# A change to a kernel

A Trainium2 kernel in raw Bass. Each change is traced through the code before it is run; then its result is given, and at the end why.

## The inputs

The reference program's inputs, by name, type and shape:

~~~text
x: float32 [32, 128, 512]
ctx_2048: float32 [32, 128, 512]
L0_attn_Wq: float32 [512, 512]
L0_attn_Wk: float32 [512, 512]
L0_attn_Wv: float32 [512, 512]
L0_attn_Wo: float32 [512, 512]
L0_xattn_gamma: float32 []
L0_ffn_w1: float32 [2048, 512]
L0_ffn_b1: float32 [2048]
L0_ffn_ln_g: float32 [2048]
L0_ffn_ln_b: float32 [2048]
L0_ffn_w2: float32 [512, 2048]
L0_ffn_b2: float32 [512]
~~~

## The kernel

This version passes the check below. Parts that the changes do not touch are left out, as marked.

~~~python
from contextlib import ExitStack
import concourse.bass as bass
import numpy as np
from concourse import mybir
F32 = mybir.dt.float32
F32R = mybir.dt.float32r
BF16 = mybir.dt.bfloat16
I16 = mybir.dt.int16
ALU = mybir.AluOpType
ACT = mybir.ActivationFunctionType
AX = mybir.AxisListType
P = 128
S = 128
D = 512
KC = D // P
NH = 16
DH = D // NH
HPC = P // DH
XH = 8
XD = S // XH
F = 2048
FC = F // P
EPS = 1e-5
MASKED = -1e30
PARTS = 2
X_BANDS = ((0, 0, 1), (1, 0, 2))
C_BANDS = ((0, 0, 2), (2, 0, 1))
STACK = 3 * XD
ROWS = STACK + PARTS
HALF = P // 2
ROUND = 12582912.0
LOW = 16384.0
def rows(ap, b, n=P):
    return ap[bass.ds(b * n, n), :]
def later(b):
    return not (isinstance(b, int) and b == 0)
def pipeline(eng, NB, depth, step, also=None):
    for t in range(depth + 1):
        step(t, lambda k: k <= t)
        if also:
            also(t)
    for t in range(depth + 1, NB):
        step(t, lambda k: True)
    for t in range(NB, NB + depth):
        step(t, lambda k: t - k < NB)
def self_attention(nc, ctx, tiles, NB, t_in, scratch, w_stage, w_abs, spare, psum, sems):
    def sb(name, shape, dt=F32):
        return tiles.enter_context(nc.sbuf_tensor("a_" + name, shape, dt))
    def sem(name):
        return ctx.enter_context(nc.semaphore("a_" + name))
    stage = [w_stage[:, n * F:(n + 1) * F].rearrange("p (c n) -> p c n", c=KC) for n in range(4)]
    magnitude = spare[:, :, :].rearrange("p b q -> p (b q)")
    w_hi = sb("w_hi", [P, KC, 3 * D], F32R)
    w_lo = sb("w_lo", [P, KC, 3 * D], F32R)
    wo_hi = sb("wo_hi", [P, KC, D], F32R)
    wo_lo = sb("wo_lo", [P, KC, D], F32R)
    ident = sb("ident", [P, P])
    ident_b = sb("ident_b", [P, P], BF16)
    mask = sb("mask", [P, P], BF16)
    barred = sb("barred", [P, P])
    cos = sb("cos", [P, DH])
    sin = sb("sin", [P, DH])
    xT = sb("xT", [P, D])
    xT_hi = sb("xT_hi", [P, KC, P], F32R)
    xT_lo = sb("xT_lo", [P, KC, P], F32R)
    x = sb("x", [P, D])
    q_raw = sb("q_raw", [P, D])
    q_sin = sb("q_sin", [P, D])
    q_rot = sb("q_rot", [P, D])
    k_sin = sb("k_sin", [P, D])
    k_cos = sb("k_cos", [P, D])
    k_rot = sb("k_rot", [P, D])
    v = sb("v", [P, KC, HPC, DH])
    qT = sb("qT", [P, KC, P])
    kT = sb("kT", [P, KC, P])
    neg_max = sb("neg_max", [P, HPC, KC])
    prob = sb("prob", [P, HPC, KC, P])
    probT = sb("probT", [P, HPC, KC, P])
    den = sb("den", [P, HPC, KC])
    rden = sb("rden", [P, HPC, KC])
    oT_hi = sb("oT_hi", [P, KC, P], F32R)
    oT_lo = sb("oT_lo", [P, KC, P], F32R)
    x1_sum = sb("x1_sum", [P, D])
    bn = sb("bn", [P, 6])
    mv = sb("mv", [P, 2])
    vare = sb("vare", [P, 1])
    neg_half = sb("neg_half", [P, 1])
    rstd = sb("rstd", [P, 1])
    x1 = sb("x1", [P, D])
    x1_part = sb("x1_part", [P, PARTS, D], F32R)
    c_in = sb("c_in", [P, D])
    c_part = sb("c_part", [P, PARTS, D], F32R)
    wide, (v_ps, q_ps, k_ps), o_ps = psum
    s_ps = [wide[:, j, :] for j in range(HPC)]
    w_ld = [sem(f"w_ld{n}") for n in range(4)]
    const_ld = sem("const_ld")
    barred_done = sem("barred_done")
    w_hi_done = sem("w_hi_done")
    w_lo_done = sem("w_lo_done")
    pool_const = sem("pool_const")
    xT_ld = sem("xT_ld")
    x_ld = sem("x_ld")
    c_ld = sem("c_ld")
    x1_st = sems["x1_st"]
    part_st = sems["part_st"]
    cpart_st = sems["cpart_st"]
    xT_hi_done = sem("xT_hi_done")
    xT_split = sem("xT_split")
    q_proj = sem("q_proj")
    k_proj = sem("k_proj")
    v_proj = sem("v_proj")
    q_raw_done = sem("q_raw_done")
    v_done = sem("v_done")
    q_rope = sem("q_rope")
    k_rope = sem("k_rope")
    q_tr = sem("q_tr")
    k_tr = sem("k_tr")
    qT_done = sem("qT_done")
    kT_done = sem("kT_done")
    score_done = [sem(f"score_done{j}") for j in range(HPC)]
    max_done = sem("max_done")
    exp_done = sem("exp_done")
    prob_tr = sem("prob_tr")
    pT_act = sem("pT_act")
    rden_done = sem("rden_done")
    norm_done = sem("norm_done")
    av_done = sem("av_done")
    oT_hi_done = sem("oT_hi_done")
    oT_lo_done = sem("oT_lo_done")
    out_done = sem("out_done")
    sum_done = sems["sum_done"]
    stat_done = sem("stat_done")
    rstd_done = sem("rstd_done")
    x1_done = sem("x1_done")
    ffn_ld = sem("ffn_ld")
    ffn_summed = sem("ffn_summed")
    x1_split = sem("x1_split")
    c_split = sem("c_split")
    pool_passed = sem("pool_passed")
    dve_passed = sem("dve_passed")
    CONSTS = 5
    def sync(sp, begin):
        def load_weight(n, w):
            sp.dma_start(stage[n][:, :, :], t_in[w]).then_inc(w_ld[n], 16)
        def step(t, on):
            if on(0):
                if later(t):
                    sp.wait_ge(xT_split, t)
                sp.dma_start(xT[:, :], rows(t_in["xT"], t)).then_inc(xT_ld, 16)
            if on(1):
                b = t - 1
                if later(b):
                    sp.wait_ge(c_split, 2 * b)
                sp.dma_start(c_in[:, :], rows(t_in["ctx"], b)).then_inc(c_ld, 16)
            if on(5):
                b = t - 5
                sp.wait_ge(x1_split, 2 * b + 2)
                for j in range(PARTS):
                    dst = scratch["x_part"][bass.ds(b * PARTS * P + j * P, P), :]
                    sp.dma_start(dst.rearrange("(d h) q -> h d q", h=XH), x1_part[:, j, :].bitcast(F32)).then_inc(
                        part_st, 16)
            if on(2):
                b = t - 2
                if later(b):
                    sp.wait_ge(sum_done, b)
                sp.dma_start(x[:, :], rows(t_in["x"], b)).then_inc(x_ld, 16)
                sp.wait_ge(c_split, 2 * b + 2)
                for j in range(PARTS):
                    dst = scratch["c_part"][bass.ds(b * PARTS * P + j * P, P), :]
                    sp.dma_start(dst.rearrange("(d h) q -> h d q", h=XH), c_part[:, j, :].bitcast(F32)).then_inc(
                        cpart_st, 16)
            if on(4):
                b = t - 4
                sp.wait_ge(x1_done, b + 1)
                sp.dma_start(rows(scratch["x1"], b), x1[:, :]).then_inc(x1_st, 16)
        load_weight(0, "wqT")
        step(0, lambda k: k == 0)
        for c, d in ((ident[:, :], t_in["ident"]), (ident_b[:, :], t_in["ident_b"]), (cos[:, :], t_in["cos"]),
                     (sin[:, :], t_in["sin"])):
            sp.dma_start(c, d).then_inc(const_ld, 16)
        sp.dma_start(mask[:, :], t_in["mask"]).then_inc(const_ld, 16)
        load_weight(1, "wkT")
        load_weight(2, "wvT")
        load_weight(3, "woT")
        def load_ffn(i):
            if i < KC:
                sp.wait_ge(w_lo_done, i + 1)
            else:
                sp.wait_ge(ffn_summed, 2 * (i - KC + 1))
            cols = slice(i % KC * F, (i % KC + 1) * F)
            sp.dma_start(w_stage[:, cols], t_in["w2T" if i < KC else "w1T"][:, cols]).then_inc(ffn_ld, 16)
        for t in range(1, 2 * KC + 2):
            step(t, lambda k: k <= t)
            if t > 1:
                load_ffn(t - 2)
        for t in range(2 * KC + 2, NB):
            step(t, lambda k: True)
        for t in range(NB, NB + 5):
            begin(t - NB)
            step(t, lambda k: t - k < NB)
    def gpsimd(pool, begin):
        pool.memset(neg_half[:, :], -0.5).then_inc(pool_const, 1)
        def copy(out, in_):
            pool.sem_inc(pool_passed, 1)
            return pool.tensor_scalar(out, in_, 1.0, 0.0, ALU.mult, ALU.add)
        def split_xT(b):
            pool.wait_ge(xT_ld, 16 * b + 16)
            if later(b):
                pool.wait_ge(q_proj, b)
                pool.wait_ge(k_proj, b)
                pool.wait_ge(v_proj, b)
            copy(xT_hi[:, :, :], xT[:, :].rearrange("p (c n) -> p c n", c=KC)).then_inc(xT_hi_done, 1)
            pool.wait_ge(xT_hi_done, b + 1)
            pool.tensor_tensor(xT_lo[:, :, :], xT[:, :].rearrange("p (c n) -> p c n", c=KC),
                               xT_hi[:, :, :].bitcast(F32), ALU.subtract).then_inc(xT_split, 1)
        def rope_q(b):
            pool.wait_ge(q_raw_done, b + 1)
            if later(b):
                pool.wait_ge(q_tr, b)
            q3 = q_raw[:, :].rearrange("p (h d) -> p h d", h=NH)
            s3 = q_sin[:, :].rearrange("p (h d) -> p h d", h=NH)
            r3 = q_rot[:, :].rearrange("p (h d) -> p h d", h=NH)
            for e in range(2):
                pool.tensor_tensor(s3[:, :, e:DH:2], q3[:, :, 1 - e:DH:2],
                                   sin[:, e:DH:2].unsqueeze(1).broadcast_to([P, NH, DH // 2]),
                                   ALU.mult).then_inc(q_rope, 1)
            pool.tensor_tensor(r3, q3, cos[:, :].unsqueeze(1).broadcast_to([P, NH, DH]),
                               ALU.mult).then_inc(q_rope, 1)
            pool.wait_ge(q_rope, 4 * b + 3)
            pool.tensor_tensor(q_rot[:, :], q_rot[:, :], q_sin[:, :], ALU.add).then_inc(q_rope, 1)
        def split2(src, part, s, b):
            copy(part[:, 0, :], src).then_inc(s, 1)
            pool.wait_ge(s, 2 * b + 1)
            pool.tensor_tensor(part[:, 1, :], src, part[:, 0, :].bitcast(F32), ALU.subtract).then_inc(s, 1)
        def power(b):
            pool.wait_ge(stat_done, 3 * b + 3)
            if later(b):
                pool.wait_ge(x1_done, b)
            pool.tensor_tensor(rstd[:, :], vare[:, :], neg_half[:, :], ALU.pow).then_inc(rstd_done, 1)
        def split_x1(b):
            pool.wait_ge(x1_done, b + 1)
            if later(b):
                pool.wait_ge(part_st, 16 * PARTS * b)
            split2(x1[:, :], x1_part, x1_split, b)
        def split_ctx(b):
            pool.wait_ge(c_ld, 16 * b + 16)
            if later(b):
                pool.wait_ge(cpart_st, 16 * PARTS * b)
            split2(c_in[:, :], c_part, c_split, b)
        def step(t, on):
            if on(1):
                rope_q(t - 1)
            if on(2):
                split_ctx(t - 2)
            if on(0):
                split_xT(t)
            if on(4):
                split_x1(t - 4)
            if on(3):
                power(t - 3)
        pool.wait_ge(pool_const, 1)
        pool.wait_ge(const_ld, 16 * CONSTS)
        for t in range(NB + 2):
            step(t, lambda k: 0 <= t - k < NB)
        begin(0)
        step(NB + 2, lambda k: k > 2)
        begin(1)
        step(NB + 3, lambda k: k > 3)
    def scalar(act):
        act.wait_ge(const_ld, 16 * CONSTS)
        act.activation(barred[:, :], mask[:, :], ACT.Copy, scale=-1.0).then_inc(barred_done, 1)
        for n in range(4):
            act.wait_ge(w_ld[n], 16)
            dst = w_hi[:, :, n * D:(n + 1) * D] if n < 3 else wo_hi[:, :, :]
            act.activation(dst, stage[n][:, :, :], ACT.Copy).then_inc(w_hi_done, 1)
        def query(b):
            act.wait_ge(q_proj, b + 1)
            if later(b):
                act.wait_ge(q_rope, 4 * b)
            act.activation(q_raw[:, :], q_ps[:, :], ACT.Copy,
                           scale=float(-1.0 / np.sqrt(np.float32(DH)))).then_inc(q_raw_done, 1)
        def values(b):
            act.wait_ge(v_proj, b + 1)
            if later(b):
                act.wait_ge(av_done, b)
            act.activation(v[:, :, :, :].rearrange("p c j d -> p (c j d)"), v_ps[:, :], ACT.Copy).then_inc(
                v_done, 1)
        def q_transposed(b):
            act.wait_ge(q_tr, b + 1)
            if later(b):
                for j in range(HPC):
                    act.wait_ge(score_done[j], b)
            act.activation(qT[:, :, :], q_ps[:, :].rearrange("p (c n) -> p c n", c=KC), ACT.Copy).then_inc(
                qT_done, 1)
        def k_transposed(b):
            act.wait_ge(k_tr, b + 1)
            act.activation(kT[:, :, :], k_ps[:, :].rearrange("p (c n) -> p c n", c=KC), ACT.Copy).then_inc(
                kT_done, 1)
        def exponentials(b, j):
            act.wait_ge(max_done, 4 * b + j + 1)
            for c in range(KC):
                last = act.activation(prob[:, j, c, :], prob[:, j, c, :], ACT.Exp, scale=-1.0,
                                      bias=neg_max[:, j, c:c + 1], accum_out=den[:, j, c:c + 1])
            last.then_inc(exp_done, 1)
        def prob_transposed(b, j):
            act.wait_ge(prob_tr, 4 * b + j + 1)
            if later(b):
                act.wait_ge(av_done, b)
            act.activation(probT[:, j, :, :], s_ps[j][:, :].rearrange("p (c n) -> p c n", c=KC), ACT.Copy).then_inc(
                pT_act, 1)
        def out_high(b):
            act.wait_ge(av_done, b + 1)
            if later(b):
                act.wait_ge(out_done, b)
            act.activation(oT_hi[:, :, :], o_ps[:, :].rearrange("p (c n) -> p c n", c=KC), ACT.Copy).then_inc(
                oT_hi_done, 1)
        def step(t, on):
            if on(1):
                values(t - 1)
                exponentials(t - 1, 0)
                exponentials(t - 1, 1)
            if on(0):
                query(t)
            if on(1):
                exponentials(t - 1, 2)
                exponentials(t - 1, 3)
            if on(2):
                out_high(t - 2)
            if on(0):
                k_transposed(t)
            if on(1):
                prob_transposed(t - 1, 0)
                prob_transposed(t - 1, 1)
            if on(0):
                q_transposed(t)
            if on(1):
                prob_transposed(t - 1, 2)
                prob_transposed(t - 1, 3)
        def sum_ffn(t):
            if 3 <= t < 2 * KC + 3:
                i = t - 3
                m, c = (1, i) if i < KC else (0, i - KC)
                act.wait_ge(ffn_ld, 16 * (i + 1))
                for half in range(2):
                    at = c * F + half * F // 2
                    if 2 * i + half > 0:
                        act.wait_ge(ffn_summed, 2 * i + half)
                    act.activation(magnitude, w_stage[:, at:at + F // 2], ACT.Abs,
                                   accum_out=w_abs[:, m, 2 * c + half:2 * c + half + 1]).then_inc(ffn_summed, 1)
        for t in range(2 * KC + 3):
            step(t, lambda k: k <= t)
            sum_ffn(t)
        for t in range(2 * KC + 3, NB):
            step(t, lambda k: True)
        for t in range(NB, NB + 2):
            step(t, lambda k: t - k < NB)
    def vector(dve, begin):
        dve.wait_ge(barred_done, 1)
        for n in range(4):
            dve.wait_ge(w_hi_done, n + 1)
            hi, lo = ((w_hi[:, :, n * D:(n + 1) * D], w_lo[:, :, n * D:(n + 1) * D]) if n < 3
                      else (wo_hi[:, :, :], wo_lo[:, :, :]))
            dve.tensor_tensor(lo, stage[n][:, :, :], hi.bitcast(F32), ALU.subtract).then_inc(w_lo_done, 1)
        def rope_k(b):
            dve.wait_ge(k_proj, b + 1)
            if later(b):
                dve.wait_ge(k_tr, b)
            k3 = k_ps[:, :].rearrange("p (h d) -> p h d", h=NH)
            s3 = k_sin[:, :].rearrange("p (h d) -> p h d", h=NH)
            c3 = k_cos[:, :].rearrange("p (h d) -> p h d", h=NH)
            for e in range(2):
                dve.tensor_tensor(s3[:, :, e:DH:2], k3[:, :, 1 - e:DH:2],
                                  sin[:, e:DH:2].unsqueeze(1).broadcast_to([P, NH, DH // 2]),
                                  ALU.mult).then_inc(k_rope, 1)
            dve.tensor_tensor(c3, k3, cos[:, :].unsqueeze(1).broadcast_to([P, NH, DH]),
                              ALU.mult).then_inc(k_rope, 1)
            dve.wait_ge(k_rope, 4 * b + 3)
            dve.tensor_tensor(k_rot[:, :], k_cos[:, :], k_sin[:, :], ALU.add).then_inc(k_rope, 1)
        def out_low(b):
            dve.wait_ge(oT_hi_done, b + 1)
            dve.tensor_tensor(oT_lo[:, :, :], o_ps[:, :].rearrange("p (c n) -> p c n", c=KC),
                              oT_hi[:, :, :].bitcast(F32), ALU.subtract).then_inc(oT_lo_done, 1)
        def maxima(b, j):
            dve.wait_ge(score_done[j], b + 1)
            if later(b):
                dve.wait_ge(prob_tr, 4 * b - 3 + j)
            for c in range(KC):
                last = dve.tensor_tensor_reduce(prob[:, j, c, :], s_ps[j][:, c * P:(c + 1) * P], barred[:, :], 1.0,
                                                -MASKED, ALU.add, ALU.min, neg_max[:, j, c:c + 1])
            last.then_inc(max_done, 1)
        def normalise(b, j):
            dve.wait_ge(exp_done, 4 * b + j + 1)
            dve.reciprocal(rden[:, j, :], den[:, j, :]).then_inc(rden_done, 1)
            dve.wait_ge(rden_done, 4 * b + j + 1)
            dve.tensor_tensor(prob[:, j, :, :], prob[:, j, :, :], rden[:, j, :].unsqueeze(2).broadcast_to([P, KC, P]),
                              ALU.mult).then_inc(norm_done, 1)
        def residual(b):
            dve.wait_ge(out_done, b + 1)
            dve.wait_ge(x_ld, 16 * b + 16)
            if later(b):
                dve.wait_ge(x1_done, b)
            dve.tensor_tensor(x1_sum[:, :], o_ps[:, :], x[:, :], ALU.add).then_inc(sum_done, 1)
        def statistics(b):
            dve.wait_ge(sum_done, b + 1)
            dve.bn_stats(bn[:, :], x1_sum[:, :]).then_inc(stat_done, 1)
            dve.wait_ge(stat_done, 3 * b + 1)
            dve.sem_inc(dve_passed, 1)
            dve.bn_aggr(mv[:, :], bn[:, :]).then_inc(stat_done, 1)
            dve.wait_ge(stat_done, 3 * b + 2)
            dve.tensor_scalar(vare[:, :], mv[:, 1:2], EPS, None, ALU.add).then_inc(stat_done, 1)
        def norm_x1(b):
            dve.wait_ge(rstd_done, b + 1)
            if later(b):
                dve.wait_ge(x1_st, 16 * b)
                dve.wait_ge(x1_split, 2 * b)
            dve.tensor_scalar(x1[:, :], x1_sum[:, :], mv[:, 0:1], rstd[:, 0:1], ALU.subtract,
                              ALU.mult).then_inc(x1_done, 1)
        def step(t, on):
            if on(1):
                maxima(t - 1, 1)
                maxima(t - 1, 2)
                maxima(t - 1, 3)
                normalise(t - 1, 0)
                normalise(t - 1, 1)
            if on(0):
                rope_k(t)
            if on(2):
                out_low(t - 2)
            if on(1):
                normalise(t - 1, 2)
                normalise(t - 1, 3)
            if on(3):
                norm_x1(t - 3)
            if on(2):
                residual(t - 2)
                statistics(t - 2)
            if on(0):
                maxima(t, 0)
        dve.wait_ge(const_ld, 16 * CONSTS)
        for t in range(NB + 1):
            step(t, lambda k: 0 <= t - k < NB)
        out_low(NB - 1)
        begin(0, 4)
        norm_x1(NB - 2)
        begin(4, 6)
        residual(NB - 1)
        statistics(NB - 1)
        begin(6, 10)
        norm_x1(NB - 1)
        begin(10, XH * KC // 2)
    def tensor(pe, begin):
        def triple(out, a_hi, a_lo, b_hi, b_lo):
            n = 0
            for a, b in ((a_hi, b_hi), (a_hi, b_lo), (a_lo, b_hi)):
                for c in range(KC):
                    last = pe.matmul(out, a[:, c, :], b[:, c, :], start=(n == 0), stop=(n == 3 * KC - 1))
                    n += 1
            return last
        def project(b, n):
            ps, done = ((q_ps, q_proj), (k_ps, k_proj), (v_ps, v_proj))[n]
            if n == 0:
                pe.wait_ge(xT_split, b + 1)
            if not later(b):
                pe.wait_ge(w_lo_done, n + 1)
            else:
                pe.wait_ge((qT_done, kT_done, v_done)[n], b)
            cols = slice(n * D, (n + 1) * D)
            triple(ps[:, :], xT_hi, xT_lo, w_hi[:, :, cols], w_lo[:, :, cols]).then_inc(done, 1)
        def transpose(src, dst, done):
            for c in range(KC):
                last = pe.transpose(dst[:, c * P:(c + 1) * P], src[:, c * P:(c + 1) * P], ident[:, :])
            last.then_inc(done, 1)
        def transpose_q(b):
            pe.wait_ge(q_rope, 4 * b + 4)
            transpose(q_rot, q_ps, q_tr)
        def transpose_k(b):
            pe.wait_ge(k_rope, 4 * b + 4)
            transpose(k_rot, k_ps, k_tr)
        def scores(b):
            pe.wait_ge(qT_done, b + 1)
            pe.wait_ge(kT_done, b + 1)
            if later(b):
                pe.wait_ge(pT_act, 4 * b)
            for c in range(KC):
                for j in range(HPC):
                    r = slice(DH * j, DH * (j + 1))
                    mm = pe.matmul(s_ps[j][:, c * P:(c + 1) * P], qT[r, c, :], kT[r, c, :],
                                   start=True, stop=True)
                    if c == KC - 1:
                        mm.then_inc(score_done[j], 1)
        def transpose_prob(b, j):
            pe.wait_ge(norm_done, 4 * b + j + 1)
            for c in range(KC):
                last = pe.transpose(s_ps[j][:, c * P:(c + 1) * P], prob[:, j, c, :], ident[:, :])
            last.then_inc(prob_tr, 1)
        def attend(b):
            pe.wait_ge(v_done, b + 1)
            pe.wait_ge(pT_act, 4 * b + 4)
            if later(b):
                pe.wait_ge(sum_done, b)
            for c in range(KC):
                for j in range(HPC):
                    last = pe.matmul(o_ps[DH * j:DH * (j + 1), c * P:(c + 1) * P], v[:, c, j, :],
                                     probT[:, j, c, :], start=True, stop=True)
            last.then_inc(av_done, 1)
        def out_third(b, n):
            if n == 0:
                pe.wait_ge(oT_hi_done, b + 1)
                if not later(b):
                    pe.wait_ge(w_lo_done, 4)
                pe.wait_ge(oT_lo_done, b + 1)
            a, w = ((oT_hi, wo_hi), (oT_hi, wo_lo), (oT_lo, wo_hi))[n]
            for c in range(KC):
                last = pe.matmul(o_ps[:, :], a[:, c, :], w[:, c, :], start=(n == 0 and c == 0),
                                 stop=(n == 2 and c == KC - 1))
            if n == 2:
                last.then_inc(out_done, 1)
        def out_projection(b):
            for n in range(3):
                out_third(b, n)
        def step(t, on):
            if on(0):
                project(t, 0)
                project(t, 1)
            if on(1):
                transpose_prob(t - 1, 0)
            if on(0):
                transpose_k(t)
            if on(1):
                transpose_prob(t - 1, 1)
            if on(0):
                project(t, 2)
                transpose_q(t)
            if on(2):
                out_third(t - 2, 0)
            if on(1):
                transpose_prob(t - 1, 2)
            if on(2):
                out_third(t - 2, 1)
            if on(1):
                transpose_prob(t - 1, 3)
            if on(2):
                out_third(t - 2, 2)
            if on(0):
                scores(t)
            if on(1):
                attend(t - 1)
        pe.wait_ge(const_ld, 16 * CONSTS)
        for t in range(NB + 1):
            step(t, lambda k: 0 <= t - k < NB)
        begin(0, 2)
        out_projection(NB - 1)
        begin(2, XH * KC // 2)
    return sync, gpsimd, scalar, vector, tensor
def cross_attention(nc, ctx, NB, t_in, scratch, psum, sems, weights):
    XG = XH // 2
    PAIRS = XH * KC // 2
    UNITS = XH * KC
    STEPS = XH
    def half(e, n=ROWS):
        return slice(HALF * e, HALF * e + n)
    def bank_of(k):
        return k % 3
    def sb(name, shape, dt=F32):
        return ctx.enter_context(nc.sbuf_tensor("b_" + name, shape, dt))
    def sem(name):
        return ctx.enter_context(nc.semaphore("b_" + name))
    xs = [[sb(f"xs{p}{g}", [P, 2, D], F32R) for g in range(2)] for p in range(2)]
    cs = [[sb(f"cs{p}{g}", [P, 2, D], F32R) for g in range(2)] for p in range(2)]
    ident = sb("ident", [P, P])
    cT_in = sb("cT_in", [P, KC, S])
    vT = [sb(f"vT{p}", [P, KC, XH, 2 * XD]) for p in range(2)]
    smax = [sb(f"smax{g}", [P, 2, 2, KC]) for g in range(2)]
    neg_max = [sb(f"neg_max{g}", [XG * KC, P]) for g in range(2)]
    max_part = [sb(f"max_part{g}", [XG * KC, PARTS, P], F32R) for g in range(2)]
    den = sb("den", [P, XH * D // P])
    rcp = sb("rcp", [P, XH * D // P])
    gamma = sb("gamma", [P, 1])
    rden = sb("rden", [P, XH * D // P])
    m_all, e_ps, av_ps = psum
    m_ps = [m_all[:, 2 * i:2 * i + 2, :] for i in range(2)]
    const_ld = sem("const_ld")
    ones_done = sem("ones_done")
    stack_ld = [[sem(f"stack_ld{p}{g}") for g in range(2)] for p in range(2)]
    cT_ld = sem("cT_ld")
    vT_done = sem("vT_done")
    score_done = [sem(f"score_done{e}") for e in range(2)]
    exp_done = sems["exp_done"]
    max_score = sem("max_score")
    max_done = sems["max_done"]
    mt_done = sem("mt_done")
    neg_done = sems["neg_done"]
    part_done = sem("part_done")
    max_ld = [[sem(f"max_ld{p}{g}") for g in range(2)] for p in range(2)]
    av_done = sem("av_done")
    heads_done = sems["heads_done"]
    heads_st = sems["heads_st"]
    den_ld = sem("den_ld")
    rden_done = sems["rden_done"]
    rden_st = sems["rden_st"]
    pool_passed = sem("pool_passed")
    STACK_LOADS = 2 * (len(X_BANDS) + len(C_BANDS))
    MAX_LOADS = 2 * PARTS
    prob, heads = [], []
    def late():
        prob.extend(sb(f"prob{i}", [P, D]) for i in range(8))
        heads.extend(sb(f"heads{g}", [P, D]) for g in range(2))
    def after(s, p):
        return s + p, 1 - p
    def before(s, p):
        return (s + p - 1, 1 - p)
    def pairs(eng, pair, apart=()):
        pair(0, True, False)
        at = 1
        for a in (*apart, NB // 2 - 1):
            if a > at:
                for s in range(at, a):
                    pair(s, False, False)
            pair(a, False, a == NB // 2 - 1)
            at = a + 1
    def alone(s, at):
        return isinstance(s, int) and s == at
    def sync(sp):
        def load_stacks(s, p, g):
            b = 2 * s + p
            sp.wait_ge(sems["part_st"], 16 * PARTS * (b + 1))
            sp.wait_ge(sems["cpart_st"], 16 * PARTS * (b + 1))
            def part_rows(src, e, part, n):
                rows_of = src[bass.ds(b * (PARTS * P) + part * P, n * P), :].rearrange(
                    "(r h) q -> r h q", h=XH)
                return rows_of[:, XG * g + 2 * e:XG * g + 2 * e + 2, :]
            for e in range(2):
                for band, part, n in X_BANDS:
                    at = HALF * e + XD * band
                    sp.dma_start(xs[p][g][at:at + n * XD, :, :].bitcast(F32),
                                 part_rows(scratch["x_part"], e, part, n)).then_inc(stack_ld[p][g], 16)
                for band, part, n in C_BANDS:
                    at = HALF * e + XD * band
                    sp.dma_start(cs[p][g][at:at + n * XD, :, :].bitcast(F32),
                                 part_rows(scratch["c_part"], e, part, n)).then_inc(stack_ld[p][g], 16)
        def load_cT(b):
            sp.dma_start(cT_in[:, :, :].rearrange("p c n -> p (c n)"), rows(t_in["ctxT"], b)).then_inc(cT_ld, 16)
        def store_heads(b, g):
            sp.wait_ge(heads_done, 2 * b + g + 1)
            sp.dma_start(scratch["heads"][bass.ds(b * (2 * P) + g * P, P), :], heads[g][:, :]).then_inc(
                heads_st[g], 16)
        def load_den(b):
            for g in range(2):
                sp.wait_ge(heads_st[g], 16 * b + 16)
                src = scratch["heads"][bass.ds(b * (2 * P) + g * P, P), :].rearrange(
                    "(h r) q -> h r q", r=2 * XD)[:, XD, :]
                sp.dma_start(den[64 * g:64 * (g + 1), :], src).then_inc(den_ld, 16)
        def store_rden(b):
            sp.wait_ge(rden_done, 2 * b + 3)
            sp.dma_start(scratch["rden"][bass.ds(b * P, P), :], rden[:, :]).then_inc(rden_st, 16)
        def begin(k):
            if k == 0:
                sp.wait_ge(ones_done, 2)
                load_stacks(0, 0, 0)
                sp.dma_start(ident[:, :], t_in["ident"]).then_inc(const_ld, 16)
                sp.dma_start(gamma[:, :], t_in["gamma"].partition_broadcast(P)).then_inc(const_ld, 16)
                sp.wait_ge(ones_done, 4)
                load_stacks(0, 0, 1)
                load_cT(0)
            if k in (1, 2):
                sp.wait_ge(ones_done, 4 + 2 * k)
                load_stacks(0, 1, k - 1)
        def step(s, p, first, last, load):
            t = 2 * s + p
            if not last:
                sp.wait_ge(vT_done, t + 1)
                load_cT(t + 1)
            if not first:
                store_heads(t - 1, 1)
                load_den(t - 1)
            if load:
                for e in range(2):
                    sp.wait_ge(score_done[e], PAIRS * t + PAIRS // 2)
                load_stacks(s + 1, p, 0)
            weights["of"].load(sp, s, p, 0)
            if not first:
                store_rden(t - 1)
            store_heads(t, 0)
            if load:
                for e in range(2):
                    sp.wait_ge(score_done[e], PAIRS * t + PAIRS)
                load_stacks(s + 1, p, 1)
            weights["of"].load(sp, s, p, 1)
        def pair(s, first, last):
            step(s, 0, first, False, not last)
            if not last:
                step(s, 1, False, last, True)
        def main():
            weights["of"].load_first(sp)
            pairs(sp, pair, apart=weights["of"].LOAD_PAIRS)
        def rest(t):
            if t == 0:
                store_heads(NB - 2, 1)
            if t == 1:
                load_den(NB - 2)
            if t == 2:
                store_rden(NB - 2)
                store_heads(NB - 1, 0)
            if t == 3:
                store_heads(NB - 1, 1)
            if t == 4:
                load_den(NB - 1)
            if t == 6:
# ... lines 709 to 721 left out
    def gpsimd(pool):
        def values(s, p, first=False):
            b = 2 * s + p
            pool.wait_ge(cT_ld, 16 * b + 16)
            if not first:
                pool.wait_ge(av_done, STEPS * (b - 1))
            pool.sem_inc(pool_passed, 1)
            pool.tensor_scalar(vT[p][:, :, :, 0:XD], cT_in[:, :, :].rearrange("p c (h d) -> p c h d", h=XH),
                               1.0, 0.0, ALU.mult, ALU.add).then_inc(vT_done, 1)
        def store_max(s, p, g, first=False):
            at = 4 * (2 * s + p) + 2 * g
            pool.wait_ge(neg_done, 2 * (2 * s + p) + g + 1)
            if not first:
                s_before, p_before = before(s, p)
                pool.wait_ge(max_ld[p_before][g], 16 * MAX_LOADS * s_before + 16 * MAX_LOADS)
            pool.sem_inc(pool_passed, 1)
            pool.tensor_scalar(max_part[g][:, 0, :], neg_max[g][:, :], 1.0, 0.0, ALU.mult, ALU.add).then_inc(
                part_done, 1)
            pool.wait_ge(part_done, at + 1)
            pool.tensor_tensor(max_part[g][:, 1, :], neg_max[g][:, :], max_part[g][:, 0, :].bitcast(F32),
                               ALU.subtract).then_inc(part_done, 1)
            pool.wait_ge(part_done, at + 2)
            pool.sem_inc(pool_passed, 1)
            for e in range(2):
                for j in range(PARTS):
                    row = HALF * e + STACK + j
                    pool.dma_start(xs[p][g][row:row + 1, :, :].rearrange("r h q -> r (h q)").bitcast(F32),
                                   max_part[g][2 * KC * e:2 * KC * (e + 1), j, :].bitcast(F32)).then_inc(max_ld[p][g], 16)
        def begin(k):
            if k == 0:
                values(0, 0, first=True)
            if k == 1:
                store_max(0, 0, 0, first=True)
        def step(s, p, first, last):
            store_max(s, p, 1, first=first)
            if not last:
                values(*after(s, p), first=first)
            weights["of"].prepare(pool, 4 * s + 2 * p)
            if not last:
                store_max(*after(s, p), 0)
                weights["of"].prepare(pool, 4 * s + 2 * p + 1)
        def main():
            for n in ("part_st", "cpart_st"):
                pool.wait_ge(sems[n], 16 * PARTS * NB)
            pool.wait_ge(sems["x1_st"], 16 * NB)
            weights["of"].constants(pool)
            for s in range(NB // 2):
                step(s, 0, s == 0, False)
                step(s, 1, False, s == NB // 2 - 1)
        return begin, main
    def scalar(act):
        def copy_heads(b, g, first=False):
            act.wait_ge(av_done, STEPS * b + KC * (g + 1))
            if not first:
                act.wait_ge(heads_st[g], 16 * b)
            act.activation(heads[g][:, :], av_ps[:, :], ACT.Copy).then_inc(heads_done, 1)
        def evict_max(b, g, first=False):
            act.wait_ge(mt_done, 2 * b + g + 1)
            if not first:
                act.wait_ge(part_done, 4 * b + 2 * g - 2)
            act.activation(neg_max[g][:, :], m_ps[0][0:XG * KC, 0, 0:P], ACT.Copy).then_inc(neg_done, 1)
        def step(t, first, second=False, last=False):
            for n in range(STEPS):
                for j in range(XG):
                    k = XG * n + j
                    act.wait_ge(score_done[k % 2], PAIRS * t + k // 2 + 1)
                    if j == 0 and not (first and n < 2):
                        act.wait_ge(av_done, STEPS * t + n - 1)
                    act.activation(prob[k % 8][:, :], e_ps[bank_of(k)][:, :], ACT.Exp, scale=0.25).then_inc(
                        exp_done, 1)
                    if j == 0 and n == 1 and not first:
                        copy_heads(t - 1, 1, first=second)
                    if j == 0 and n == 5:
                        copy_heads(t, 0, first=first)
                if n == 0:
                    evict_max(t, 1, first=first)
                if n == 4 and not last:
                    evict_max(t + 1, 0)
        def pair(s, first, last):
            step(2 * s, first)
            step(2 * s + 1, False, second=first, last=last)
        evict_max(0, 0, first=True)
        pairs(act, pair)
        copy_heads(NB - 1, 1)
# ... lines 806 to 819 left out
        def begin(u, to):
            while u < to:
                pair_max(0, u)
                u += 1
        def step(s, p, first, second, last):
            t = 2 * s + p
            for n in range(STEPS):
                if n == 5 and not first:
                    reciprocals(t - 1, first=second)
                if not last:
                    for j in range(2):
                        pair_max(t + 1, 2 * n + j)
        def pair(s, first, last):
            step(s, 0, first, False, False)
            weights["of"].scale(dve, s)
            if not last:
                step(s, 1, False, first, False)
        def main():
            dve.memset(rcp[:, :], 0.0).then_inc(rden_done, 1)
            dve.wait_ge(rden_done, 1)
            dve.wait_ge(const_ld, 32)
            pairs(dve, pair, apart=(weights["of"].SCALE_PAIR,))
        def rest(t):
            if t == 2:
                reciprocals(NB - 2)
            if t == 6:
                reciprocals(NB - 1)
# ... lines 847 to 862 left out
        def transpose_max(s, p, g, beside):
            pe.wait_ge(max_done, beside)
            pe.transpose(m_ps[0][0:XG * KC, 0, 0:P], smax[g][:, :, :, :].rearrange("p e b c -> p (e b c)"),
                         ident[:, :]).then_inc(mt_done, 1)
# ... lines 867 to 900 left out
        def step(s, p, first, second, last):
            t = 2 * s + p
            def attended(n, part):
                if n:
                    products(s, p, n - 1, part, first=first)
                elif not first:
                    products(*before(s, p), STEPS - 1, part)
            for n in range(STEPS):
                score(s, p, 2 * n, (0, 1), first)
                for j in range(2):
                    if not last:
                        u = 2 * n + j
                        max_unit(*after(s, p), u, after_mt={2: 2 * t + 2, 10: 2 * t + 3}.get(u))
                    if j == 0:
                        attended(n, 0)
                    score(s, p, 2 * n + 1, (j,), first)
                attended(n, 1)
                if n == 0:
                    transpose_max(s, p, 1, PAIRS * (t + 1) + (0 if last else 1))
                if n == 4 and not last:
                    transpose_max(*after(s, p), 0, PAIRS * (t + 1) + 9)
        def pair(s, first, last):
            step(s, 0, first, False, False)
            step(s, 1, False, first, last)
        def begin(u, to):
            if u == 0:
                pe.wait_ge(ones_done, 10)
                pe.wait_ge(const_ld, 32)
            while u < to:
                max_unit(0, 0, u, first=True, after_mt=1 if u == 10 else None)
                if u == 9:
                    transpose_max(0, 0, 0, 9)
                u += 1
        def main():
            pe.wait_ge(sems["sum_done"], NB)
            pairs(pe, pair)
            for part in range(2):
                products(NB // 2 - 1, 1, STEPS - 1, part)
        return begin, main
    return late, ones, (sync, gpsimd, scalar, vector, tensor), xs[1][1]
def feed_forward(nc, ctx, NB, t_in, scratch, stage, w_abs, psum, sems, out):
    N1 = F // D
    B1_ROWS = 3
    LAG = 4
    def sb(name, shape, dt=F32):
        return ctx.enter_context(nc.sbuf_tensor("c_" + name, shape, dt))
    def sem(name):
        return ctx.enter_context(nc.semaphore("c_" + name))
# ... lines 949 to 1083 left out
    CONSTS = 2
    VECTORS = 3
    class Weights:
        LOAD_PAIRS = (7, 9)
        SCALE_PAIR = 3
        SLOTS = (14, 34)
        def load_first(self, sp):
            sp.dma_start(b1_in, t_in["b1"].unsqueeze(0)).then_inc(b1_ld, 16)
# ... lines 1092 to 1111 left out
        def constants(self, pool):
            pool.memset(neg_half[:, :], -0.5).then_inc(pool_const, 1)
            pool.memset(magic_low[:, :], ROUND + LOW).then_inc(pool_const, 1)
            pool.memset(neg_low[:, :], -LOW).then_inc(pool_const, 1)
            pool.memset(up_dq[:, :], 1.0).then_inc(pool_const, 1)
# ... lines 1117 to 1124 left out
        def prepare(self, pool, slot):
# ... lines 1126 to 1131 left out
            if slot == 4:
                self.fold(pool, w_abs, 2 * KC, 0)
                for m in range(2):
                    pool.dma_start(scratch["w_sums"][m].rearrange("(p one) -> p one", one=1), w_abs[:, m, 0:1]).then_inc(
                        w_sum_st, 16)
            if slot == 5:
                pool.wait_ge(w_sum_st, 32)
                for m in range(2):
                    pool.dma_start(w_total[:, m, :], scratch["w_sums"][m].partition_broadcast(P)).then_inc(w_total_ld, 16)
            if slot == 6:
                pool.wait_ge(w_total_ld, 32)
# ... lines 1143 to 1149 left out
        def round(self, pool, m, c, work):
            part = stage[:, c * F:(c + 1) * F]
            dst = (w1 if m == 0 else w2)[:, :, :].rearrange("p a b -> p (a b)")
            n = KC * m + c
            if work == 0:
# ... lines 1155 to 1163 left out
            if work == 2:
                pool.wait_ge(w_clipped, n + 1)
                pool.tensor_scalar(dst[:, c * F:(c + 1) * F], part, 1.0, -ROUND, ALU.mult, ALU.add).then_inc(w_done, 1)
        def scale(self, dve, s):
            if isinstance(s, int) and s == self.SCALE_PAIR:
                dve.wait_ge(w_mean_done, 1)
                dve.reciprocal(w_scale[:, :], w_mean[:, :]).then_inc(w_scale_done, 1)
    weights = Weights()
    def sync(sp, rest):
        def step(t, on):
            if on(0):
                if later(t):
                    sp.wait_ge(x2_sum_done, t)
                if isinstance(t, int):
                    for g in range(2):
                        sp.wait_ge(sems["heads_st"][g], 16 * t + 16)
                    sp.wait_ge(sems["rden_st"], 16 * t + 16)
                    sp.wait_ge(sems["x1_st"], 16 * t + 16)
                src = scratch["heads"][bass.ds(t * (2 * P), 2 * P), :].rearrange(
                    "(h r) q -> h r q", r=2 * XD)[:, 0:XD, :]
                sp.dma_start(head[:, :], src).then_inc(up_ld, 16)
                src = scratch["rden"][bass.ds(t * XH, XH), :].unsqueeze(1).broadcast_to([XH, XD, D])
                sp.dma_start(rden[:, :], src).then_inc(up_ld, 16)
                sp.dma_start(x1[:, :], rows(scratch["x1"], t)).then_inc(up_ld, 16)
            if on(1):
                sp.wait_ge(x2_done, t - 0)
                sp.dma_start(rows(scratch["x2"], t - 1), x2[:, :]).then_inc(x2_st, 16)
            if on(8):
                sp.wait_ge(result_done, t - 7)
                sp.dma_start(rows(out, t - 8), result[:, :]).then_inc(out_st, 16)
            if on(5):
                b = t - 5
                sp.wait_ge(x2_st, 16 * b + 16)
                if later(b):
                    sp.wait_ge(x2_b2_done, b)
                sp.dma_start(x2_again[:, :], rows(scratch["x2"], b)).then_inc(x2_again_ld, 16)
        def settle(t):
            rest(t)
# ... lines 1202 to 1205 left out
        pipeline(sp, NB, 8, step, also=settle)
# ... lines 1207 to 1209 left out
        def x2_var(b):
            pool.wait_ge(up_stat, 2 * b + 2)
            pool.sem_inc(pool_passed, 1)
            pool.tensor_scalar(up_var[:, :], up_mv[:, 1:2], 1.0, EPS, ALU.mult, ALU.add).then_inc(up_var_done, 1)
        def x2_power(b):
            pool.wait_ge(up_var_done, b + 1)
            if later(b):
                pool.wait_ge(x2_done, b)
            pool.tensor_tensor(up_rstd[:, :], up_var[:, :], neg_half[:, :], ALU.pow).then_inc(up_rstd_done, 1)
        def x2_ratio(b):
            pool.wait_ge(up_rstd_done, b + 1)
            pool.sem_inc(pool_passed, 1)
            pool.tensor_scalar(up_ratio[:, :], up_mv[:, 1:2], up_rstd[:, 0:1], up_rstd[:, 0:1], ALU.mult,
                               ALU.mult).then_inc(up_ratio_done, 1)
        def x2_mean_square(b):
            pool.wait_ge(up_ratio_done, b + 1)
            pool.sem_inc(pool_passed, 1)
            pool.tensor_scalar(up_ms[:, :], up_ratio[:, :], 1.0, EPS, ALU.mult, ALU.add).then_inc(up_ms_done, 1)
# ... lines 1228 to 1276 left out
        def drained(t, k):
            return isinstance(t, int) and NB <= t - k < NB + LAG - 2
        def h_mean_square(b):
            pool.wait_ge(dn_ss_done, b + 1)
            pool.sem_inc(pool_passed, 1)
            pool.tensor_scalar(dn_ms[:, :], dn_ss[:, :], 1.0 / F, EPS, ALU.mult, ALU.add).then_inc(dn_ms_done, 1)
# ... lines 1283 to 1287 left out
        def y_variance(b):
            pool.wait_ge(dn_stat, 2 * b + 2)
            pool.sem_inc(pool_passed, 1)
            pool.tensor_scalar(dn_var[:, :], dn_mv[:, 1:2], 1.0, EPS, ALU.mult, ALU.add).then_inc(dn_var_done, 1)
# ... lines 1292 to 1304 left out
        def step(t, on):
            if on(2):
                x2_mean_square(t - 2)
                up_power(t - 2)
            if on(3):
                undo_scale(t - 3)
            if on(1):
                scale_heads(t - 1)
            if on(5):
                negative_mean(t - 5)
            if on(2):
                take_scale(t - 2)
            elif drained(t, 2):
                take_scale(t - 2, new=False)
            if on(5):
                mid_variance(t - 5)
            if on(2):
                move_scale(t - 2)
            elif drained(t, 2):
                move_scale(t - 2)
            if on(5):
                mid_power(t - 5)
            if on(7):
                y_variance(t - 7)
            if on(1):
                x2_var(t - 1)
                x2_power(t - 1)
            if on(5):
                h_mean_square(t - 5)
            if on(7):
                final_power(t - 7)
            if on(5):
                down_power(t - 5)
            if on(1):
                x2_ratio(t - 1)
# ... lines 1340 to 1385 left out
        def step(t, on):
            if on(6):
                round_h(t - 6)
            if on(5):
                h_square(t - 5)
            if on(6):
                hq_transposed(t - 6)
            if on(3):
                xq_transposed(t - 3)
            if on(4):
                silu(t - 4)
            if on(5):
                h_ln_square(t - 5)
            if on(4):
                gelu(t - 4)
# ... lines 1401 to 1526 left out
        def step(t, on):
            if on(8):
                final_norm(t - 8)
            if on(6):
                h_scales(t - 6)
            if on(2):
                x2_max(t - 2)
            if on(7):
                down(t - 7)
            if on(2):
                x2_scales(t - 2)
            if on(7):
                y_stats(t - 7)
            if on(1):
                add_x1(t - 1)
            if on(5):
                gain(t - 5)
            if on(1):
                x2_stats(t - 1)
            if on(6):
                hq_transposed(t - 6)
            if on(5):
                offset(t - 5)
            if on(2):
                quantise_x2(t - 2)
            if on(6):
                down_scale(t - 6)
                add_b2(t - 6)
            if on(1):
                x2_norm(t - 1)
            if on(5):
                h_max(t - 5)
        pipeline(dve, NB, 8, step, also=rest)
    def tensor(pe):
        pe.wait_ge(const_ld, 16 * CONSTS)
        pe.wait_ge(sems["exp_done"], XH * KC * NB)
        pe.wait_ge(sems["max_done"], XH * KC // 2 * NB)
        pe.wait_ge(sems["neg_done"], 2 * NB)
        pe.wait_ge(sems["heads_done"], 2 * NB)
# ... lines 1566 to 1606 left out
        def step(t, on):
            if on(3):
                transpose_x2(t - 3)
            if on(6):
                transpose_h(t - 6, 0)
                transpose_h(t - 6, 1)
                multiply_down(t - 6)
            if on(3):
                multiply_up(t - 3)
        pipeline(pe, NB, 6, step)
    return weights, (sync, gpsimd, scalar, vector, tensor)
def decoder_layer(nc, NB, t_in, out):
    def dram(name, shape, dt=F32):
        return nc.dram_tensor(name, shape, dt, kind="Internal").ap()
    x1 = dram("scratch_x1", [NB * P, D])
    x2 = dram("scratch_x2", [NB * P, D])
    x_part = dram("scratch_x_part", [NB * PARTS * P, D])
    c_part = dram("scratch_c_part", [NB * PARTS * P, D])
    heads = dram("scratch_heads", [NB * 2 * P, D])
    rden = dram("scratch_rden", [NB * XH, D])
    per_part = rden.rearrange("r (c q) -> (r c) q", q=XH * D // P)
    w_sums = dram("scratch_w_sums", [2, P])
    with ExitStack() as ctx:
        stage = ctx.enter_context(nc.sbuf_tensor("stage", [P, KC * F], F32))
        w_abs = ctx.enter_context(nc.sbuf_tensor("w_abs", [P, 2, 2 * KC], F32))
        psum = (ctx.enter_context(nc.psum_tensor("wide", [P, F // D, D], F32)),
                [ctx.enter_context(nc.psum_tensor(f"bank{i}", [P, D], F32)) for i in range(3)],
                ctx.enter_context(nc.psum_tensor("sums", [P, D], F32)))
        sems = {n: ctx.enter_context(nc.semaphore(n))
                for n in ("x1_st", "part_st", "cpart_st", "sum_done", "exp_done", "max_done", "neg_done", "heads_done",
                          "rden_done", "rden_st")}
        sems["heads_st"] = [ctx.enter_context(nc.semaphore(f"heads_st{g}")) for g in range(2)]
        weights = {}
        late, ones, attn, spare = cross_attention(nc, ctx, NB, t_in, {"x_part": x_part, "c_part": c_part, "heads": heads,
                                                               "rden": per_part}, psum, sems, weights)
        with ExitStack() as tiles:
            own = self_attention(nc, ctx, tiles, NB, t_in, {"x1": x1, "x_part": x_part, "c_part": c_part}, stage, w_abs,
                                 spare, psum, sems)
        late()
# ... lines 1646 to 1663 left out
        def _(act):
            own[2](act)
            attn[2](act)
            ffn[2](act)
# ... lines 1668 to 1680 left out
    def bf16(a):
        return (a.astype(np.float32).view(np.uint32) >> 16).astype(np.uint16)
# ... lines 1683 to 1693 left out
def kernel(**inputs):
# ... lines 1695 to 1697 left out
    x, ctx = a["x"], a["ctx_2048"]
    NB = x.shape[0]
    def rows_first(w):
        return np.ascontiguousarray(w.T.reshape(w.shape[1] // P, P, w.shape[0]).transpose(1, 0, 2))
    def features_first(v):
        return np.ascontiguousarray(v.reshape(NB, S, KC, P).transpose(0, 3, 2, 1)).reshape(NB * P, D)
# ... lines 1704 to 1714 left out
    t_in = {k[3:]: nc.dram_tensor(k, v.shape, mybir.dt.from_np(v.dtype), kind="ExternalInput").ap()
            for k, v in arrays.items()}
    for k in ("ident_b", "mask"):
        t_in[k] = t_in[k].bitcast(BF16)
    out = nc.dram_tensor("out_0", (NB * P, D), F32, kind="ExternalOutput").ap()
# ... lines 1720 to 1723 left out
~~~

## The check

Each version is built for the chip and then run in the instruction-level simulator with its race detector on. The run must end, and the outputs must be finite and agree with the reference within bounds. A version can fail by a data race, a semaphore race, a deadlock, NaN or inf, wrong values, a read of memory that it has not written, or a refusal by the build. The simulator fills memory that was never written with NaN and refuses most reads of bytes that still belong to an earlier tile. The race detector takes semaphore waits and drains, with what follows from them, as order. Queue order serves between TensorE's matmuls and transposes, except in the row-tile case below; on another engine it does not order a compute instruction's write after an earlier compute instruction's read, whatever the distance. It also counts as data races, when nothing orders them, two engines on one PSUM bank and 32-partition quadrant, reads included; two matmuls from different row tiles of one tiling mode into one bank and quadrant; and two Pool instructions in which different Q7 cores both read or both write the same 16 partitions, the cores being counted from each operand's start partition. A wait on an engine's compute instruction covers its earlier compute instructions. Most reads of SBUF or PSUM bytes last written under another tensor's name are refused, padding included.

## Change 1, to the kernel above

~~~diff
--- before.py
+++ after.py
@@ -143,22 +143,22 @@
         def load_weight(n, w):
             sp.dma_start(stage[n][:, :, :], t_in[w]).then_inc(w_ld[n], 16)
         def step(t, on):
-            if on(0):
-                if later(t):
-                    sp.wait_ge(xT_split, t)
-                sp.dma_start(xT[:, :], rows(t_in["xT"], t)).then_inc(xT_ld, 16)
-            if on(1):
-                b = t - 1
-                if later(b):
-                    sp.wait_ge(c_split, 2 * b)
-                sp.dma_start(c_in[:, :], rows(t_in["ctx"], b)).then_inc(c_ld, 16)
-            if on(5):
-                b = t - 5
+            if on(6):
+                b = t - 6
                 sp.wait_ge(x1_split, 2 * b + 2)
                 for j in range(PARTS):
                     dst = scratch["x_part"][bass.ds(b * PARTS * P + j * P, P), :]
                     sp.dma_start(dst.rearrange("(d h) q -> h d q", h=XH), x1_part[:, j, :].bitcast(F32)).then_inc(
                         part_st, 16)
+            if on(0):
+                if later(t):
+                    sp.wait_ge(xT_split, t)
+                sp.dma_start(xT[:, :], rows(t_in["xT"], t)).then_inc(xT_ld, 16)
+            if on(1):
+                b = t - 1
+                if later(b):
+                    sp.wait_ge(c_split, 2 * b)
+                sp.dma_start(c_in[:, :], rows(t_in["ctx"], b)).then_inc(c_ld, 16)
             if on(2):
                 b = t - 2
                 if later(b):
@@ -195,7 +195,7 @@
                 load_ffn(t - 2)
         for t in range(2 * KC + 2, NB):
             step(t, lambda k: True)
-        for t in range(NB, NB + 5):
+        for t in range(NB, NB + 6):
             begin(t - NB)
             step(t, lambda k: t - k < NB)
     def gpsimd(pool, begin):
@@ -250,22 +250,23 @@
         def step(t, on):
             if on(1):
                 rope_q(t - 1)
+            if on(5):
+                split_x1(t - 5)
+            if on(0):
+                split_xT(t)
+            if on(3):
+                power(t - 3)
             if on(2):
                 split_ctx(t - 2)
-            if on(0):
-                split_xT(t)
-            if on(4):
-                split_x1(t - 4)
-            if on(3):
-                power(t - 3)
         pool.wait_ge(pool_const, 1)
         pool.wait_ge(const_ld, 16 * CONSTS)
         for t in range(NB + 2):
             step(t, lambda k: 0 <= t - k < NB)
         begin(0)
         step(NB + 2, lambda k: k > 2)
+        step(NB + 3, lambda k: k > 3)
         begin(1)
-        step(NB + 3, lambda k: k > 3)
+        step(NB + 4, lambda k: k > 4)
     def scalar(act):
         act.wait_ge(const_ld, 16 * CONSTS)
         act.activation(barred[:, :], mask[:, :], ACT.Copy, scale=-1.0).then_inc(barred_done, 1)
@@ -331,10 +332,11 @@
             if on(1):
                 prob_transposed(t - 1, 0)
                 prob_transposed(t - 1, 1)
+            if on(1):
+                prob_transposed(t - 1, 2)
             if on(0):
                 q_transposed(t)
             if on(1):
-                prob_transposed(t - 1, 2)
                 prob_transposed(t - 1, 3)
         def sum_ffn(t):
             if 3 <= t < 2 * KC + 3:
@@ -530,11 +532,12 @@
                 transpose_prob(t - 1, 1)
             if on(0):
                 project(t, 2)
-                transpose_q(t)
             if on(2):
                 out_third(t - 2, 0)
             if on(1):
                 transpose_prob(t - 1, 2)
+            if on(0):
+                transpose_q(t)
             if on(2):
                 out_third(t - 2, 1)
             if on(1):
~~~

### Trace

1. Hunks in order.
 - SP `step`: the `x_part` store goes from `on(5)`, third, to `on(6)`, first. Touches x1_split, part_st, x1_part.
 - SP tail: `range(NB, NB + 6)`, so `begin(5)` is also called.
 - Pool `step`: split_x1 goes from `on(4)` to `on(5)`, split_ctx goes last, power precedes it.
 - Pool tail: `step(NB + 3, ...)` before `begin(1)`, then a new `step(NB + 4, k > 4)`.
 - ACT: `prob_transposed(t - 1, 2)` before `q_transposed(t)`.
 - PE: `transpose_q(t)` after `transpose_prob(t - 1, 2)`.

2. Store coverage. Blocks stored are t-6 for t = 6..NB+5, hence 0..NB-1. Pool's split_x1 runs blocks 0..NB-4 in the loop, NB-3 at NB+2, NB-2 at NB+3, NB-1 at NB+4. Each block once. Visible `begin` acts only for k = 0, 1, 2, so `begin(5)` is empty.

3. Does split_x1 deadlock with its own store? split_x1(b), Pool step b+5, waits `part_st, 16 * PARTS * b`, the store of b-1, which is the first act of SP step b+5. That store waits x1_split 2b, made in Pool step b+4. SP leaves step b+4 on x1_done b+1, made in DVE step b+3, and on c_split 2b+6 from the end of Pool step b+4. No edge points back to Pool step b+5.

4. norm_x1(b), DVE step b+3, waits `x1_split, 2 * b`, and split_x1(b-1) is now in Pool step b+4, one step later. Does DVE hold up something Pool needs first? b=1: DVE step 4 stops at norm_x1(1). Pool step 4 finishes: power(1) needs statistics(1) from DVE step 3 and x1_done 1. Pool step 5 begins with rope_q(4): q_raw_done 5 needs ACT query(4), behind exponentials(3,0) and (3,1). Their maxima are issued before norm_x1 in DVE step 4, or at the end of DVE step 3. project(4,0) needs xT_split 5 from Pool step 4. So rope_q(4) runs, then split_x1(0), and DVE is released. For general b the part_st wait is the one in step 3.

5. power(t-3) waits x1_done t-3, norm_x1(t-4) in DVE step t-1, which needs split_x1(t-5). The new order in Pool step t puts split_x1(t-5) before power(t-3), so the chain runs forward. Its statistics need residual(t-3): out_done from PE step t-1 and x from SP step t-1. PE step t-1 needs rope_q(t-1), first in Pool step t.

6. Can split_ctx(t-2) stand last? It needs c_ld from SP step t-1 and cpart_st 32(t-2), also SP step t-1. That step waits c_split up to 2(t-2), made in Pool step t-1, and sum_done t-3 from DVE step t-2. SP step t waits c_split 2(t-1) only after issuing xT(t), which Pool took earlier. At t=2, split_xT(2) is fed by SP's earlier `xT` load. Forward.

7. PE/ACT pair. `transpose_q(t)` waits rope_q(t), Pool step t+1; Pool step t needs only PE step t-1 and earlier, besides DVE step t-1. ACT now waits `prob_tr, 4 * b + j + 1` for j=2 before q_tr; PE issues that transpose before transpose_q. It needs normalise(t-1,2), behind exponentials 2, behind query(t), which needs rope_q(t-1). out_third(t-2,0), now earlier, needs out_high in ACT before k_transposed and out_low in DVE before normalise 2. No cycle.

8. PSUM. q_ps is overwritten by transpose_q after q_rope, which follows query's read; project(t+1,0) waits qT_done. ACT reads s_ps[2] after prob_tr; scores wait `pT_act, 4 * b`. The o_ps group stays open across transposes into other banks, so first_mm there cannot clear it, as the Trainium skill's PSUM page says zero regions are per bank.

9. Data hazards. x1 is overwritten after x1_split 2b and x1_st 16b. x1_part is overwritten after part_st, and the DMA follows x1_split 2b+2. vare and rstd: statistics(b+1) follows norm_x1(b), which waits rstd_done; power(b) waits x1_done b. part_st increments of successive blocks are separated by split_x1's wait, so no 32-count mixes blocks.

10. Tail. norm_x1(NB-2) needs split_x1(NB-3), Pool step NB+2, behind values(0,0) (cT from SP begin(0)) and the store of NB-4 behind SP begin(2), which waits ones_done 8. `ones` is left out, so its producer cannot be checked; PE's begin(0,2) already waits for 10, and it feeds DVE's begin(0,4) before this norm. norm_x1(NB-1) needs split_x1(NB-2), moved ahead of begin(1)'s neg_done wait, and power(NB-1). SP step NB+3 issues the store of NB-3 before waiting x1_done NB. split_x1(NB-1) follows store_max, fed by DVE's begin(6,10), already issued. SP NB+5 then completes part_st for Pool's `main`.

11. Late tiles: the x1_part store of NB-1 is still SP's last act before `main`, and Pool's constants wait for full part_st. Weighing all, a pass is forecast; the riskiest edge is norm_x1's wait on the delayed split_x1, closed by the order split_x1 before power and the store first in SP's step. The residual doubt is the unseen `ones`.

Verdict before the run: it passes the check (chance of passing: 88 in 100).

### Result

The version passed the check. It also gave the right result on a Trainium2 chip.

## Why change 1 passed

A near version deadlocked:

~~~text
DeadlockException: Deadlock detected!
simulate(): machine quiescent with 53 timeline(s) still parked — deadlock:
  core 0 I-11343: parked on SemWait { wait: SyncWait { sync_type: semaphore, id: 176, ant_name: Some("a_x1_split"), wait_mode: sem_ge_imm, wait_value: Some(4), wait_reg: None }, receive_overhead_ns: 7 }
  core 0 I-115: parked on SemWait { wait: SyncWait { sync_type: semaphore, id: 177, ant_name: Some("a_c_split"), wait_mode: sem_ge_imm, wait_value: Some(10), wait_reg: None }, receive_overhead_ns: 0 }
[cut]
~~~

From that version to this one:

~~~diff
--- before.py
+++ after.py
@@ -144,13 +144,4 @@
             sp.dma_start(stage[n][:, :, :], t_in[w]).then_inc(w_ld[n], 16)
         def step(t, on):
-            if on(0):
-                if later(t):
-                    sp.wait_ge(xT_split, t)
-                sp.dma_start(xT[:, :], rows(t_in["xT"], t)).then_inc(xT_ld, 16)
-            if on(1):
-                b = t - 1
-                if later(b):
-                    sp.wait_ge(c_split, 2 * b)
-                sp.dma_start(c_in[:, :], rows(t_in["ctx"], b)).then_inc(c_ld, 16)
             if on(6):
                 b = t - 6
@@ -160,4 +151,13 @@
                     sp.dma_start(dst.rearrange("(d h) q -> h d q", h=XH), x1_part[:, j, :].bitcast(F32)).then_inc(
                         part_st, 16)
+            if on(0):
+                if later(t):
+                    sp.wait_ge(xT_split, t)
+                sp.dma_start(xT[:, :], rows(t_in["xT"], t)).then_inc(xT_ld, 16)
+            if on(1):
+                b = t - 1
+                if later(b):
+                    sp.wait_ge(c_split, 2 * b)
+                sp.dma_start(c_in[:, :], rows(t_in["ctx"], b)).then_inc(c_ld, 16)
             if on(2):
                 b = t - 2
~~~

The danger is a ring between SP and Pool. In Pool step 6, `split_x1(1)` waits `part_st` 32, the store of block 0. `split_ctx(4)`, which raises `c_split` to 10, now stands last in that step. SP issues the store of block 0 in its own step 6 (`b = t - 6`). Its step also holds `sp.wait_ge(c_split, 2 * b)` for b = 5, value 10.

This version puts `if on(6):` first in SP's step. The store then needs only `x1_split` 2, from `split_x1(0)` in Pool step 5. It lands, Pool passes `split_x1(1)`, and `split_ctx(4)` then frees SP.

The near version put the `c_in` load before the store. SP parked on `c_split` 10, which the message prints. The other printed wait, `a_x1_split` 4, is likely DVE's `norm_x1(2)`: SP's own wait for 4 stands later in its queue. Pool's wait on `part_st` 32 is in the cut part, so it is likely, not shown.

The rule comes from the code: an engine meets its waits in program order, so an increment queued behind a wait cannot feed what that wait needs. The message agrees with it.

The trace in hindsight. The forecast was right. Step 3 decided it: the store is "the first act of SP step b+5", and for b = 1 it needs only `x1_split` 2, from Pool step 5. Step 6 noted SP's wait on `c_split` 2(t-1) but did not pair it with the store, the ring that the near version shows.

Step 7 is false where it says "Pool step t needs only PE step t-1 and earlier, besides DVE step t-1". That step also waits `xT_ld` and, for later blocks, `part_st` from SP step t, and `q_raw_done` from ACT's `query(t-1)`.

Step 10 rested on the left-out `ones`; the pass settles that doubt for this run. It also credits PE's `begin(0, 2)` with too much: that call issues units 0 and 1 only, while DVE's `begin(0, 4)` takes units 0 to 3. Units 2 and 3 come from PE's next `begin`, after `out_projection(NB - 1)`, whose `out_low` DVE has already issued.

To carry over. When a split that waits for a store is moved ahead of another split in one engine's step, check that the storing queue issues that store before any wait on the split now placed behind it.
